# A change to a kernel

A Trainium2 kernel in raw Bass. Each change is traced through the code before it is run; then its result is given, and at the end why.

## The inputs

From the reference program:

~~~python
kernel_name = 'mk_gnn_resnorm_d4_gnn_r32_1d32cd'
~~~

The reference program's inputs, by name, type and shape:

~~~text
x: float32 [3125, 128]
src: int32 [50000]
dst: int32 [50000]
edge_attr_64: float32 [50000, 64]
edge_type_32: int32 [50000]
edge_type_8: int32 [50000]
edge_weight: float32 [50000]
node_type_16: int32 [3125]
L0_gnn_lin_neigh_w: float32 [3, 128, 128]
L0_gnn_lin_root_w: float32 [3, 128, 128]
L0_gnn_lin_root_b: float32 [3, 128]
L0_gnn_ln_w: float32 [3, 128]
L0_gnn_ln_b: float32 [3, 128]
L1_gnn_We1: float32 [64, 128]
L1_gnn_be1: float32 [128]
L1_gnn_We2: float32 [128, 128]
L1_gnn_be2: float32 [128]
L1_gnn_Wt: float32 [1, 128]
L1_gnn_bt: float32 [128]
L1_gnn_Wn1: float32 [256, 128]
L1_gnn_bn1: float32 [128]
L1_gnn_Wn2: float32 [128, 128]
L1_gnn_bn2: float32 [128]
L2_gnn_W1: float32 [8, 128, 128]
L2_gnn_Wl1: float32 [128, 128]
L2_gnn_b1: float32 [128]
L2_gnn_W2: float32 [8, 128, 128]
L2_gnn_Wl2: float32 [128, 128]
L2_gnn_b2: float32 [128]
L3_gnn_Wk: float32 [2, 16, 128, 128]
L3_gnn_Wq: float32 [2, 16, 128, 128]
L3_gnn_Wv: float32 [2, 16, 128, 128]
L3_gnn_Wa: float32 [2, 16, 128, 128]
L3_gnn_Watt: float32 [2, 8, 32, 16, 16]
L3_gnn_Wmsg: float32 [2, 8, 32, 16, 16]
L3_gnn_pri: float32 [2, 8, 32]
L3_gnn_skip: float32 [2, 16]
L3_gnn_ln_g: float32 [2, 128]
L3_gnn_ln_b: float32 [2, 128]
L3_gnn_ff_w: float32 [128, 128]
L3_gnn_ff_b: float32 [128]
~~~

## The kernel

This version passes the check below. Parts that the changes do not touch are left out, as marked.

~~~python
from contextlib import ExitStack
import itertools
import concourse.bass as bass
from concourse import mybir
ALU = mybir.AluOpType
ACT = mybir.ActivationFunctionType
AX = mybir.AxisListType
F32 = mybir.dt.float32
I32 = mybir.dt.int32
ds = bass.ds
P = 128
N = 3125
E = 50000
H = 128
NB = -(-N // P)
NP = NB * P
LAST = N - (NB - 1) * P
LAST_ROWS = 64
TABLE_NODES = (NB - 1) * P + LAST_ROWS
BANKS = -(-NB // 4)
U = 16
HALF = U // 2
QUADS = U // 4
TILES = 4 * -(-E // (4 * P))
STEPS = -(-(-(-E // P) + NB - 1) // U) * U
TRIPS = STEPS // U
ALL_QUADS = STEPS // 4
SHARE_TILES = 2 * 2 * ALL_QUADS
EDGE_TILES = -(-E // P)
TILE_QUADS = -(-EDGE_TILES // 4)
# ... lines 31 to 56 left out
        self.sem, self.base = sem, 0
    def at(self, count):
        return count + self.base
# ... lines 60 to 73 left out
def build(nc, A, out):
    ctx = ExitStack()
    with ctx:
        def sb(name, shape, dt=F32):
            return ctx.enter_context(nc.sbuf_tensor(name, shape, dt))
        def signal(name):
            return Signal(ctx.enter_context(nc.semaphore(name)))
        def dram(name, shape, dt=F32):
            return nc.dram_tensor(name, shape, dt, kind="Internal").ap()
        table = dram("table", [NP, H])
        table8 = dram("table8", [NP * R8, H])
        table32 = dram("table32", [TABLE_NODES * T32, 2 * H])
# ... lines 86 to 109 left out
        idx_s = sb("idx_s", [P, STEPS], I32)
        rsum = sb("rsum", [P, NB])
        deg = sb("deg", [P, NB])
        Xn = sb("Xn", [P, NB, H])
        Lx = sb("Lx", [P, NB, H])
        work = sb("work", [P, 3 * NP])
        XT, HF = work[:, 0:NP], work[:, 2 * NP:3 * NP]
        Hn = work[:, NP:2 * NP].rearrange("p (b f) -> p b f", f=H)
        deep = work[:, NP:NP + 4 * DEEP * P].rearrange("p (u e) -> p u e", e=P)
        link = sb("link", [P, GSTEPS * P + 1])
        grown = sb("grown", [1, 4, P])
        pos_i = sb("pos_i", [P, NB], I32)
        tile_type = sb("tile_type", [P, SORT_TILES], I32)
        onehot = sb("onehot", [P, U, P])
        red = sb("red", [P, 4, NB])
        wts = sb("wts", [P, 6, H])
        vecs = sb("vecs", [P, 16])
        bc = sb("bc", [P, 2, H])
        brow = sb("brow", [1, H])
        arena = sb("arena", [P, 23936])
        ring = arena[:, 23936 - RING * 2 * H:23936]
        arena_at = nc.sbuf_base - 4 * 23936
        ring_at = arena_at + 4 * (23936 - RING * 2 * H)
        ps = ctx.enter_context(nc.psum_tensor("ps", [P, 8, 512], F32))
        acc, misc = ps[:, 0:7, :], ps[:, 7, :]
        accf = acc.rearrange("p a b -> p (a b)")
        acc_nodes = accf[:, 0:NP].rearrange("p (b f) -> p b f", f=H)
        iota_ps, spare = misc[:, 0:P], accf[:, NP:NP + NB]
        quad_sums = misc[0:ALL_QUADS, :]
        loaded = signal("loaded")
        stored = signal("stored")
        consts = signal("consts")
        vdone = signal("vdone")
        pdone = signal("pdone")
        idx_ready = signal("idx_ready")
        placed = signal("placed")
        weights_in = signal("weights_in")
        fetched = signal("fetched")
        go = signal("go")
        gathered = [signal(f"gathered{u}") for u in range(U)]
        arrived = signal("arrived")
        onehot_ready = signal("onehot_ready")
        step_ready = signal("step_ready")
        quad_done = signal("quad_done")
        turned = signal("turned")
        evac = signal("evac")
        made = signal("made")
        copied = signal("copied")
        mixed = signal("mixed")
        centred = signal("centred")
        squared = signal("squared")
        varied = signal("varied")
        rooted = signal("rooted")
        scaled = signal("scaled")
        node_in = [signal(f"node_in{b}") for b in range(NB)]
        group_in = [signal(f"group_in{g}") for g in range(SORT_TILES // 4)]
        group_out = [signal(f"group_out{r}") for r in range(6)]
        rows_ready = signal("rows_ready")
        ring_in = [signal(f"ring_in{u}") for u in range(HALF)]
        ring_out = [signal(f"ring_out{u}") for u in range(U)]
        edge_out = [signal(f"edge_out{u}") for u in range(2)]
        row_in = [signal(f"row_in{r}") for r in range(QUADS)]
        cols_turned = signal("cols_turned")
        cols_copied = signal("cols_copied")
        cols_stored = signal("cols_stored")
        summed = signal("summed")
        totals_out = signal("totals_out")
        members_made = signal("members_made")
        produced = signal("produced")
        weighed = signal("weighed")
        paired = signal("paired")
        row_below, row_split = arena[0:CROWS, 0:NB], arena[0:CROWS, 32:32 + NB]
        rows_before = arena[:, 64:64 + NB]
        count_c, thr_c, base_c, dd_c = (arena[0:NB, 100 + r:101 + r] for r in range(4))
        split_below = arena[0:NB, 128:128 + CCOLS]
        count_d, base_d, dd_d = (arena[0:NB, 544 + 32 * r:544 + 32 * r + NB] for r in range(3))
        dd_w = arena[0:NB, 640:640 + P]
        reached = arena[0:NB, 1024:1024 + STEPS]
        split_rows, blk_ps, delta_ps = acc[0:NB, 5, 0:CCOLS], acc[:, 6, 0:STEPS], acc[:, 5, 0:STEPS]
        dst_i = Hn[0:CROWS, 0:4, :].rearrange("p a b -> p (a b)").bitcast(I32)[:, 0:CCOLS]
# ... lines 190 to 229 left out
        with nc.Block() as block:
# ... lines 231 to 290 left out
            def _(dve):
# ... lines 292 to 346 left out
                ch(dve.tensor_scalar(slot_f, tile_f, float(EDGE_TILES - 1), None, ALU.min))
                ch(dve.tensor_scalar(turn_f, slot_f, float(RING), None, ALU.is_ge))
                for r in range(2, -(-EDGE_TILES // RING)):
# ... lines 350 to 363 left out
                    cols = STEPS if f in (1, 4) else TILES
                    ch(dve.tensor_copy(dests[f][:, 0:cols], acc[:, f, 0:cols]))
                ch(dve.tensor_scalar(dv_s[:, :], dl_s[:, :], 1.0, None, ALU.add))
                ch(dve.tensor_tensor(dl_s[:, :], dl_s[:, :], blk128, ALU.subtract))
                ch(dve.scalar_tensor_tensor(valid, dl_s[:, :], 0.0, valid, ALU.is_ge, ALU.mult))
                ch(dve.scalar_tensor_tensor(valid, dl_s[:, :], float(P), valid, ALU.is_lt, ALU.mult))
                ch(dve.tensor_tensor(dv_s[:, :], dv_s[:, :], valid, ALU.mult))
                ch(dve.scalar_tensor_tensor(dl_s[:, :], dl_s[:, :], 1.0, valid, ALU.add, ALU.mult))
                ch(dve.tensor_scalar(dl_s[:, :], dl_s[:, :], 1.0, None, ALU.subtract))
                ch(dve.tensor_copy(idx_s[:, 0:TILES], src_s[:, 0:TILES]))
                ch.close()
        loaded.base, stored.base, consts.base, made.base, turned.base, mixed.base, copied.base = 16, 64, 10, 5, 9, 1, 1
        def onehots(dve, weight, after=None, iota=None, home=onehot):
            depth = home.shape[1] // 4
            if iota is None:
                iota = iota_row[:, :]
            else:
                ch = Chain(dve, vdone)
                ch(dve.tensor_copy(iota, iota_row[:, :]))
                ch.close()
            def body(i, first):
                for q in range(QUADS):
                    n = i * QUADS + q
                    j = i * U + 4 * q
                    at = 4 * (n % depth)
                    if n >= depth:
                        dve.wait_ge(quad_done.sem, quad_done.at(n - depth + 1))
                    if weight is None:
                        is_dst = dve.tensor_tensor(home[:, at:at + 4, :], iota.unsqueeze(1).to_broadcast([P, 4, P]),
                                                   dl_s[:, ds(j, 4)].unsqueeze(2).to_broadcast([P, 4, P]), ALU.is_equal)
                    else:
                        for c in range(4):
                            is_dst = dve.tensor_scalar(home[:, at + c, :], iota, dl_s[:, ds(j + c, 1)], weight[:, ds(j + c, 1)],
                                                       ALU.is_equal, ALU.mult)
                    is_dst.then_inc(onehot_ready.sem, 1)
                    if after is not None:
                        after(i, q, first)
            trips(dve, body)
        def gathers(pool, tab, width, freed, joins=None, rest=4):
            handed = [0]
            def hand_over(k):
                pool.wait_ge(gathered[k % U].sem, gathered[k % U].at(64 * (k // U) + 16 * min(4, EDGE_TILES - 4 * k)))
                if joins is not None:
                    joins(pool, k)
                pool.sem_inc(arrived.sem, 1)
            for t in range(EDGE_TILES):
                if t % 4 == 0 and t >= RING:
                    freed(pool, (t - RING + 3 + NB - 1) // 4)
# ... lines 412 to 421 stand in the diff
            regs, places = addresses(pe, blk_i[0:1, j:j + n], PSUM_AT, 0, (NB - 1) * P)
            return regs, [v // 4 for v in places]
        def step_slots(eng, j, n=U, behind=(0,)):
            regs, places = addresses(eng, slot_i[0:1, j:j + n], arena_at, 23936 - RING * 2 * H, 23936 - 2 * H)
            columns = [[(v + 4 * b) // 4 for v in places] for b in behind]
            return (regs, *columns)
        def step_need(eng, n):
            return eng.value_load(need_i[0:1, ds(n, 1)], min_val=1, max_val=TILE_QUADS)
        totals_sb = XT[0:ALL_QUADS, 1024:1536]
        by_quad = XT[0:ALL_QUADS, 0:STEPS].rearrange("p (c n) -> p c n", c=4)
        quad_block = XT[0:ALL_QUADS, 512:516]
        def quad_total(pe, n):
            mm = pe.matmul(quad_sums, picks[:, ALL_QUADS - n:2 * ALL_QUADS - n], deep[:, 4 * (n % DEEP):4 * (n % DEEP) + 4, :].rearrange("p c e -> p (c e)"),
                           start=(n == 0), stop=(n == ALL_QUADS - 1), skip_group_check=True)
            if n == ALL_QUADS - 1:
                mm.then_inc(summed.sem, 1)
        def take_totals(act):
            act.wait_ge(summed.sem, summed.at(1))
            act.activation(totals_sb, quad_sums, ACT.Copy).then_inc(totals_out.sem, 1)
        def add_totals(pe):
            pe.wait_ge(totals_out.sem, totals_out.at(1))
            for c in range(4):
                pe.matmul(spare, totals_sb[:, c * P:(c + 1) * P], members[0:ALL_QUADS, c, :], start=(c == 0), stop=(c == 3), skip_group_check=True)
        def quad_members(dve):
            ch = Chain(dve, vdone)
            ch(dve.tensor_tensor(by_quad, blk_i[0:ALL_QUADS, 0:STEPS].rearrange("p (n c) -> p c n", c=4),
                                 ident[0:ALL_QUADS, 0:ALL_QUADS].unsqueeze(1).to_broadcast([ALL_QUADS, 4, ALL_QUADS]), ALU.mult))
            ch(dve.tensor_reduce(quad_block, by_quad, AX.X, ALU.add))
            ch(dve.tensor_scalar(quad_block, quad_block, -float(PSUM_AT), 1.0 / (4 * P), ALU.add, ALU.mult))
            ch(dve.tensor_tensor(members[0:ALL_QUADS, :, :], iota_row[0:ALL_QUADS, 0:NB].unsqueeze(1).to_broadcast([ALL_QUADS, 4, NB]),
                                 quad_block.unsqueeze(2).to_broadcast([ALL_QUADS, 4, NB]), ALU.is_equal))
            dve.sem_inc(members_made.sem, 1)
            ch.close()
        def totals_over():
            summed.base += 1
            totals_out.base += 1
        def release_steps(dve, n):
            need = step_need(dve, n)
            dve.wait_ge(onehot_ready.sem, onehot_ready.at(n + 1))
            dve.wait_ge(arrived.sem, need + arrived.base)
            dve.sem_inc(step_ready.sem, 1)
        def quad_pass_over():
            onehot_ready.base += ALL_QUADS
            quad_done.base += ALL_QUADS
        def gather_pass_over():
            quad_pass_over()
            arrived.base += TILE_QUADS
            for k in range(TILE_QUADS):
                gathered[k % U].base += 16 * min(4, EDGE_TILES - 4 * k)
        def fill_rows(pe, row):
            for k in range(BANKS):
                a, b, blocks = span(k)
                if row is None:
                    pe.matmul(accf[:, a:b], ident[:, :], zeros[:, 0:b - a], start=True, stop=False, skip_group_check=True)
                else:
                    pe.matmul(accf[:, a:b].rearrange("p (b f) -> p b f", f=H), ones[0:1, :],
                              row.unsqueeze(1).to_broadcast([1, len(blocks), H]), start=True, stop=False, skip_group_check=True)
        def turn_nodes(pe, source, need):
            for k in range(BANKS):
                need(k)
                for b in span(k)[2]:
                    mm = pe.transpose(accf[:, b * P:(b + 1) * P],
                                      source[:, b, :] if len(source.shape) == 3 else source[:, b * P:(b + 1) * P], ident[:, :])
                mm.then_inc(turned.sem, 1)
        def normalise(ch, dve, src, dst):
            mean, var = red[:, 0, :], red[:, 1, :]
            def over(v):
                return v.unsqueeze(2).to_broadcast([P, NB, H])
            ch(dve.tensor_reduce(mean, src, AX.X, ALU.add))
            ch(dve.tensor_scalar(mean, mean, 1.0 / H, None, ALU.mult))
            dve.tensor_tensor(dst, src, over(mean), ALU.subtract).then_inc(centred.sem, 1)
            dve.wait_ge(squared.sem, squared.at(1))
            ch(dve.tensor_reduce(var, arena[:, 0:NP].rearrange("p (b f) -> p b f", f=H), AX.X, ALU.add))
            dve.tensor_scalar(var, var, 1.0 / H, EPS, ALU.mult, ALU.add).then_inc(varied.sem, 1)
            dve.wait_ge(rooted.sem, rooted.at(1))
            ch(dve.reciprocal(var, var))
            return dve.tensor_tensor(dst, dst, over(var), ALU.mult)
        def normalise_act(act, dst):
            act.wait_ge(centred.sem, centred.at(1))
            act.activation(arena[:, 0:NP], dst.rearrange("p b f -> p (b f)"), ACT.Square).then_inc(squared.sem, 1)
            act.wait_ge(varied.sem, varied.at(1))
            act.activation(red[:, 1, :], red[:, 1, :], ACT.Sqrt).then_inc(rooted.sem, 1)
        def normalised():
            for s in (centred, squared, varied, rooted):
                s.base += 1
        def residual_norm_phase(prepare=None):
            with nc.Block() as block:
                @block.scalar
                def _(act):
# ... lines 511 to 522 left out
        def table_phase(src, scale=1.0, bias=0.0, loads=(), w=None, row=None, index=None):
            with nc.Block() as block:
                @block.sync
                def _(sp):
                    load_phase_part(sp, loads)
                    if w is not None:
                        sp.wait_ge(copied.sem, copied.at(BANKS))
                        sp.dma_start(table.rearrange("(b p) f -> p b f", p=P),
# ... lines 531 to 542 left out
                                          row.unsqueeze(1).to_broadcast([1, len(blocks), H]), start=True, stop=False, skip_group_check=True)
                            for b in blocks:
                                mm = pe.matmul(accf[:, b * P:(b + 1) * P], XT[:, b * P:(b + 1) * P], w,
                                               start=(row is None), stop=True, skip_group_check=True)
                            mm.then_inc(made.sem, 1)
                @block.scalar
                def _(act):
                    act.wait_ge(loaded.sem, loaded.at(16 * len(loads)))
                    for k in range(BANKS):
                        a, b, _ = span(k)
                        act.wait_ge(turned.sem, turned.at(k + 1))
                        act.activation(XT[:, a:b], accf[:, a:b], ACT.Identity, scale=scale, bias=bias).then_inc(evac.sem, 1)
                @block.vector
                def _(dve):
                    ch = Chain(dve, vdone)
                    if index is not None:
                        ch(dve.scalar_tensor_tensor(w1_f, src_s[:, 0:TILES], float(index[1]), index[0][:, 0:TILES], ALU.mult, ALU.add))
                        ch(dve.tensor_copy(idx_s[:, 0:TILES], w1_f))
                    if w is not None:
                        for k in range(BANKS):
                            a, b, _ = span(k)
                            dve.wait_ge(made.sem, made.at(k + 1))
                            dve.tensor_copy(HF[:, a:b], accf[:, a:b]).then_inc(copied.sem, 1)
                    ch.close()
            loaded.base += 16 * len(loads)
            turned.base += BANKS
            evac.base += BANKS
            if w is not None:
                made.base += BANKS
                copied.base += BANKS
                stored.base += 16
        w1_f = arena[:, 7000:7000 + TILES]
        def aggregate_phase(tab, weight, root=None, row=None, sums=None, edges=None, ahead=None):
            with nc.Block() as block:
                @block.gpsimd
                def _(pool):
                    if ahead:
# ... lines 580 to 586 stand in the diff
                        ahead.vector(dve)
                    def then(i, q, first):
                        release_steps(dve, i * QUADS + q)
                        if edges:
                            edges.join(i, q, first)
                    onehots(dve, weight, then, iota=None if edges or sums else iota_ps, home=deep)
                    if sums:
                        quad_members(dve)
                    if edges:
                        edges.join_last(dve)
                @block.tensor
                def _(pe):
                    if ahead:
                        ahead.tensor(pe)
                    fill_rows(pe, row)
                    def root_product(b):
                        pe.matmul(accf[:, b * P:(b + 1) * P], XT[:, b * P:(b + 1) * P], root, start=False, stop=False, skip_group_check=True)
                    if edges:
                        pe.wait_ge(loaded.sem, loaded.at(16 * edges.LOADS))
                    def fetch(n):
                        if n >= ALL_QUADS:
                            return None
                        return step_blocks(pe, 4 * n, 8), step_slots(pe, 4 * n, 8)
                    held = [None]
                    def body(i, first):
                        if edges is None:
                            block_regs, blocks = step_blocks(pe, i * U)
                            slot_regs, slots = step_slots(pe, i * U)
                        elif first:
                            held[0] = fetch(0)
                        for u in range(U):
                            if u % 4 == 0:
                                if edges:
                                    edges.hidden(pe, i, u // 4, first)
                                if edges and u % 8 == 0:
                                    (block_regs, blocks), (slot_regs, slots) = held[0]
                                if sums:
# ... lines 624 to 626 left out
                            if u % 4 == 2 and edges:
                                if u % 8 == 2:
                                    held[0] = fetch(i * QUADS + u // 4 + 2)
                                edges.output(pe, i, u // 4, first)
                            o = deep[:, (i * U + u) % (4 * DEEP), :]
                            b, slot = (blocks[u % 8], slots[u % 8]) if edges else (blocks[u], slots[u])
# ... lines 633 to 638 left out
                            if edges and u % 8 == 7:
                                release(pe, block_regs + slot_regs)
                        if edges is None:
                            release(pe, block_regs + slot_regs)
                    trips(pe, body)
                    if edges:
                        edges.products_last(pe)
# ... lines 646 to 656 left out
                if edges:
                    @block.sync
                    def _(sp):
                        edges.transfers(sp)
                    @block.scalar
                    def _(act):
                        edges.activations(act)
# ... lines 664 to 669 left out
            if edges:
                edges.over()
# ... lines 672 to 846 left out
        def sp_table(sp):
            whole = table.rearrange("(b p) f -> p b f", p=P)
# ... lines 849 to 863 left out
        def act_squares(act, k, src, done, home=None):
            act.wait_ge(centred.sem, centred.at(done))
# ... lines 866 to 961 left out
                            for b in span(k)[2]:
                                inst = dve.scalar_tensor_tensor(Xn[:, b, :], Hn[:, b, :], red[:, 1, b:b + 1], Lx[:, b, :], ALU.mult, ALU.add)
                            ch(inst)
                            dve_mean(ch, dve, k, Xn, red)
                        dve_deviation(ch, dve, 2 * BANKS, 2)
                    for k in range(BANKS):
                        dve_scale(dve, k, src)
                        if last and k > 1:
                            dve_add_row(dve, k - 2, HF, lin_b[:, 0, :], k - 1, copied)
                    if last:
                        for k in range(BANKS - 2, BANKS):
                            dve_add_row(dve, k, HF, lin_b[:, 0, :], k + 1, copied)
                    else:
                        for k in range(BANKS):
                            dve_add_row(dve, k, root_v, lin_b[:, l + 1, :], BANKS + k + 1, None)
                    ch.close()
            loaded.base += 16 * len(loads)
            mixed.base += BANKS
            evac.base += BANKS
            scaled.base += BANKS
            for s in (centred, squared):
                s.base += BANKS * (2 if last else 1)
            for s in (varied, rooted):
                s.base += 2 if last else 1
            table_made(not last)
        first_level_phase()
        for l in range(L0):
            aggregate_phase(table, w_s, sums=(l == 0), edges=EdgeShare(l - 1) if l else None)
            level_phase(l)
        if STAGE >= 2:
            Wn2, bn2_bc = wts[:, 1, :], lin_b[:, 1, :]
            hidden = arena[:, 0:HALF * H].rearrange("p (r f) -> p r f", r=HALF)
            relu_h = arena[:, 2048:2048 + 4 * RELUS * H].rearrange("p (r f) -> p r f", r=4 * RELUS)
            with nc.Block() as block:
                @block.gpsimd
                def _(pool):
                    def freed(pool, n):
# ... lines 999 to 1005 stand in the diff
                    for k in range(TILE_QUADS):
                        if 4 * k >= RING:
                            sp.wait_ge(mixed.sem, mixed.at((4 * k - RING + 3 + NB - 1) // 4 + 1))
                        if k >= HALF:
                            sp.wait_ge(arrived.sem, arrived.at(k - HALF + 1))
                        sp.dma_start(pairs[:, 4 * k % RING:4 * k % RING + 4, H:2 * H],
                                     edge_part[4 * k:4 * k + 4, :, :].rearrange("t e f -> e t f")).then_inc(ring_in[k % HALF].sem, 16)
                @block.vector
                def _(dve):
                    def join(i, q, first):
                        if not (first and q < 2):
                            add(i * QUADS + q - 2, (q - 2) % QUADS, not (first and q < 4))
                    def add(n, q, reused):
                        r = 4 * (q % 2)
                        slot_regs, slots, partners = step_slots(dve, n * 4, 4, behind=(0, H))
                        dve.wait_ge(arrived.sem, step_need(dve, n) + arrived.base)
                        if reused:
                            dve.wait_ge(evac.sem, evac.at(n - 1))
                        for c in range(4):
                            sum_ = dve.tensor_tensor(hidden[:, r + c, :], arena[:, ds(slots[c], H)], arena[:, ds(partners[c], H)], ALU.add)
                        release(dve, slot_regs)
                        sum_.then_inc(mixed.sem, 1)
                    onehots(dve, None, join, home=deep)
                    for q in range(2, QUADS):
                        add(ALL_QUADS - QUADS + q, q, True)
                @block.scalar
                def _(act):
                    def body(i, first):
                        for q in range(QUADS):
                            n = i * QUADS + q
                            r = 4 * (q % 2)
                            act.wait_ge(mixed.sem, mixed.at(n + 1))
                            if n >= RELUS:
                                act.wait_ge(quad_done.sem, quad_done.at(n - RELUS + 1))
                            act.activation(relu_h[:, 4 * (n % RELUS):4 * (n % RELUS) + 4, :], hidden[:, r:r + 4, :], ACT.Relu).then_inc(evac.sem, 1)
                    trips(act, body)
                    take_totals(act)
                @block.tensor
                def _(pe):
# ... lines 1045 to 1049 left out
                    def body(i, first):
                        block_regs, blocks = step_blocks(pe, i * U)
                        for u in range(U):
# ... lines 1053 to 1057 left out
                            o, b = deep[:, (i * U + u) % (4 * DEEP), :], blocks[u]
                            mm = pe.matmul(accf[:, ds(b, P)], relu_h[:, (i * U + u) % (4 * RELUS), :], o,
# ... lines 1060 to 1204 left out
        if STAGE >= 3:
# ... lines 1206 to 1259 left out
            with nc.Block() as block:
# ... lines 1261 to 1298 left out
                def _(dve):
# ... lines 1300 to 1305 left out
                    ch(dve.tensor_copy(idx_s[:, 0:TILES], w1_f))
# ... lines 1307 to 1365 left out
        if STAGE >= 4:
# ... lines 1367 to 1396 left out
            vals = arena[:, 7600:7600 + U * H].rearrange("p (r f) -> p r f", r=U)
            msgs = arena[:, 9648:9648 + U * H].rearrange("p (r f) -> p r f", r=U)
# ... lines 1399 to 1409 left out
            def place_rows(pool, src, b):
                pool.indirect_dma_start(sorted_x, bass.IndirectOffsetOnAxis(ap=pos_i[:, b:b + 1], axis=0),
# ... lines 1412 to 1422 left out
            def by_type_phase(src, weights, sorted_y, layer=None, heard=False):
# ... lines 1424 to 1428 left out
                with nc.Block() as block:
# ... lines 1430 to 1452 left out
                    def _(pe):
                        regs = [pe.alloc_register(f"at_{next(loads)}") for n in range(SORT_TILES)]
                        for t in range(0, SORT_TILES, U):
                            part = regs[t:t + U]
# ... lines 1457 to 1526 left out
            def key_value_table_phase(columns):
                turned_cols = onehot[0:ALL_QUADS, 0:4, :].rearrange("p c e -> p (c e)")
                units = [(b, half, kv) for b in range(NB) for half in range(2) for kv in range(2)]
                with nc.Block() as block:
                    @block.gpsimd
                    def _(pool):
                        for b in range(NB):
                            pool.indirect_dma_start(kvq(b), None, sorted_kvq,
                                                    bass.IndirectOffsetOnAxis(ap=pos_i[:, b:b + 1], axis=0)).then_inc(node_in[b].sem, 16)
# ... lines 1536 to 1539 left out
                    def _(sp):
# ... lines 1541 to 1543 left out
                        for m in range(2 * NB):
# ... lines 1545 to 1548 left out
                            sp.dma_start(table32.rearrange("(n t) f -> n t f", t=T32)[b * P:b * P + rows, half * 16:(half + 1) * 16, :],
# ... lines 1550 to 1587 left out
                                act.wait_ge(turned.sem, turned.at(b + 1))
                                act.activation(key_ring[:, b % 2, :], ps[:, 0, 0:P], ACT.Copy).then_inc(rows_ready.sem, 1)
                            act.wait_ge(made.sem, made.at(n + 1))
                            if m >= 3 and kv == 0:
                                act.wait_ge(ring_out[m % 3].sem, ring_out[m % 3].at(16 * (m // 3)))
                            act.activation(rows32[:, m % 3, :, kv * H:kv * H + 64].rearrange("p t (g c) -> p g t c", g=2),
                                           ps[:, 4 * kv:4 * kv + 2, :].rearrange("p g (t c) -> p g t c", c=32), ACT.Copy).then_inc(evac.sem, 1)
                    @block.vector
                    def _(dve):
                        for n, (b, half, kv) in enumerate(units):
                            m = n // 2
                            if n % 4 == 0:
                                dve.wait_ge(turned.sem, turned.at(b + 1))
                                dve.tensor_copy(value_ring[:, b % 2, :], ps[:, 1, 0:P]).then_inc(scaled.sem, 1)
                            dve.wait_ge(made.sem, made.at(n + 1))
                            if m >= 3 and kv == 0:
                                dve.wait_ge(ring_out[m % 3].sem, ring_out[m % 3].at(16 * (m // 3)))
                            dve.tensor_copy(rows32[:, m % 3, :, kv * H + 64:(kv + 1) * H].rearrange("p t (g c) -> p g t c", g=2),
                                            ps[:, 4 * kv + 2:4 * kv + 4, :].rearrange("p g (t c) -> p g t c", c=32)).then_inc(copied.sem, 1)
                for s in (turned, rows_ready, scaled):
                    s.base += NB
                for s in (made, evac, copied):
                    s.base += len(units)
                for s in node_in:
                    s.base += 16
                for r in range(3):
                    ring_out[r].base += 16 * len(range(r, 2 * NB, 3))
            def score_phase():
                AHEAD = 7
                cols_ring = onehot[:, :, :].rearrange("p (r c) e -> p r (c e)", c=4)
                across_ring = deep.rearrange("p (r c) e -> p r (c e)", c=4)
                with nc.Block() as block:
                    @block.gpsimd
                    def _(pool):
                        stored_quads = [-1]
                        def freed(pool, n):
                            pool.wait_ge(mixed.sem, mixed.at(n + 1))
# ... lines 1625 to 1631 stand in the diff
                            for q in range(QUADS):
                                n = i * QUADS + q
                                if not first:
                                    sp.wait_ge(ring_out[q].sem, ring_out[q].at(64 * i))
                                slot_regs, slots = step_slots(sp, n * 4, 4, behind=(H,))
                                for s in slots:
                                    sp.lower_ap(arena[:, ds(s, H)])
                                sp.wait_ge(arrived.sem, step_need(sp, n) + arrived.base)
                                for c in range(4):
                                    sp.dma_start(values[ds(n * 4 + c, 1), :, :].rearrange("a e f -> (a e) f"),
                                                 arena[:, ds(slots[c], H)]).then_inc(ring_out[q].sem, 16)
                                release(sp, slot_regs)
                        trips(sp, body)
                        for q in range(QUADS):
                            sp.wait_ge(ring_out[q].sem, ring_out[q].at(64 * TRIPS))
                    @block.scalar
                    def _(act):
                        for n in range(ALL_QUADS):
                            if n >= QUADS:
                                act.wait_ge(onehot_ready.sem, onehot_ready.at(n - QUADS + 1))
                            act.dma_start(cols_ring[:, n % QUADS, :], col_rows[n, :].partition_broadcast(P)).then_inc(row_in[n % QUADS].sem, 16)
                    @block.vector
                    def _(dve):
                        def across(n):
                            dve.wait_ge(row_in[n % QUADS].sem, row_in[n % QUADS].at(16 * (n // QUADS + 1)))
                            if n >= DEEP:
                                dve.wait_ge(made.sem, made.at(n - DEEP + 1))
                            dve.tensor_scalar(across_ring[:, n % DEEP, :], cols_ring[:, n % QUADS, :], node_no[:, 0:1], None,
                                              ALU.is_equal).then_inc(onehot_ready.sem, 1)
                        def multiply(n):
                            slot_regs, slots = step_slots(dve, n * 4, 4)
                            dve.wait_ge(arrived.sem, step_need(dve, n) + arrived.base)
                            dve.wait_ge(made.sem, made.at(n + 1))
                            if n >= 2:
                                dve.wait_ge(copied.sem, copied.at(n - 1))
                            for c in range(4):
                                product = dve.tensor_tensor(prod[:, n % 2, c, :], arena[:, ds(slots[c], H)], ps[:, n % 8, c * P:(c + 1) * P], ALU.mult)
                            product.then_inc(mixed.sem, 1)
                            release(dve, slot_regs)
                        def reduce(n):
                            dve.wait_ge(mixed.sem, mixed.at(n + 1))
                            dve.tensor_reduce(score[:, 4 * n:4 * n + 4, :].rearrange("p s h -> p (s h)"),
                                              prod[:, n % 2, :, :].rearrange("p s (h o) -> p (s h) o", o=HS), AX.X, ALU.add).then_inc(copied.sem, 1)
                        for n in range(AHEAD):
                            across(n)
                        for n in range(ALL_QUADS):
                            if n + AHEAD < ALL_QUADS:
                                across(n + AHEAD)
                            multiply(n)
                            if n > 0:
                                reduce(n - 1)
                        reduce(ALL_QUADS - 1)
                    @block.tensor
                    def _(pe):
                        Qn_flat = Qn.rearrange("p b f -> p (b f)")
                        for n in range(ALL_QUADS):
                            if n % QUADS == 0:
                                block_regs, blocks = step_blocks(pe, n * 4)
                                for b in blocks:
                                    pe.lower_ap(Qn_flat[:, ds(b, P)])
                            pe.wait_ge(onehot_ready.sem, onehot_ready.at(n + 1))
                            if n >= 8:
                                pe.wait_ge(mixed.sem, mixed.at(n - 7))
                            for c, b in enumerate(blocks[n % QUADS * 4:n % QUADS * 4 + 4]):
                                mm = pe.matmul(ps[:, n % 8, c * P:(c + 1) * P], across_ring[:, n % DEEP, c * P:(c + 1) * P],
                                               Qn_flat[:, ds(b, P)], start=True, stop=True)
                            mm.then_inc(made.sem, 1)
                            if n % QUADS == QUADS - 1:
                                release(pe, block_regs)
                onehot_ready.base += ALL_QUADS
                arrived.base += TILE_QUADS
                for q in range(TILE_QUADS):
                    gathered[q % U].base += 16 * min(4, EDGE_TILES - 4 * q)
                for s in row_in:
                    s.base += 16 * TRIPS
                for s in (mixed, made, copied):
                    s.base += ALL_QUADS
                for s in ring_out[0:QUADS]:
                    s.base += 64 * TRIPS
            def softmax_phase():
                wide = arena[:, 14256:14256 + STEPS * HEADS].rearrange("p (g x) -> p g x", g=GSTEPS)
                with nc.Block() as block:
                    @block.vector
                    def _(dve):
                        ch = Chain(dve, vdone)
                        for g0, g1 in ((0, 12), (12, GSTEPS)):
                            dve.tensor_tensor(wide.rearrange("p g (c h) -> p g c h", h=HEADS)[:, g0:g1, :, :],
                                              score.rearrange("p (c g) h -> p g c h", g=GSTEPS)[:, g0:g1, :, :],
                                              keep[:, :].rearrange("p (c g) -> p g c", g=GSTEPS)[:, g0:g1, :].unsqueeze(3).to_broadcast([P, g1 - g0, CHUNKS, HEADS]),
                                              ALU.min).then_inc(mixed.sem, 1)
                        dve.wait_ge(turned.sem, turned.at(7))
                        turned_scores = accf[:, 0:LINKS]
                        rev = slice(None, None, -1)
                        out_f = rows[:, 4, :].rearrange("p (c h) -> p h c", h=HEADS)
                        out_b = rows[:, 5, :].rearrange("p (c h) -> p h c", h=HEADS)
                        in_f = rows[:, 2, :].rearrange("p (h c) -> p h c", h=HEADS)
                        in_b = rows[:, 3, :].rearrange("p (h c) -> p h c", h=HEADS)
                        def scan_f(links, first, op, data=scan_in):
                            return dve.tensor_tensor_scan(ahead, links[:, 0:LINKS], data, first, ALU.min, op)
                        def scan_b(links, first, op, data=scan_in):
                            return dve.tensor_tensor_scan(behind[:, rev], links[:, 1:LINKS + 1][:, rev], data[:, rev], first, ALU.min, op)
                        def carries(whole, none, op):
                            ch(dve.tensor_copy(rows[:, 0, :].rearrange("p (h c) -> p h c", h=HEADS), misc[0:1, P:2 * P].rearrange("p (c h) -> p h c", h=HEADS)))
                            ch(dve.tensor_copy(rows[:, 1, :].rearrange("p (h c) -> p h c", h=HEADS),
                                               misc[0:1, 2 * P:3 * P].rearrange("p (c h) -> p h c", h=HEADS)[:, :, rev]))
                            for r in range(2):
                                ch(dve.tensor_tensor_scan(rows[:, 2 + r, :], whole[:, r, :], rows[:, r, :], none, ALU.min, op))
                                ch(dve.memset(rows[:, 4 + r, :], none))
                            ch(dve.tensor_copy(out_f[:, :, 1:CHUNKS], in_f[:, :, 0:CHUNKS - 1]))
                            dve.tensor_copy(out_b[:, :, rev][:, :, 1:CHUNKS], in_b[:, :, 0:CHUNKS - 1]).then_inc(copied.sem, 1)
                        ch(scan_f(link, -BIG, ALU.max, turned_scores))
                        scan_b(link, -BIG, ALU.max, turned_scores).then_inc(copied.sem, 1)
                        ch(dve.tensor_scalar(join, link[:, :], TINY, None, ALU.max))
# ... lines 1745 to 1802 left out
            def message_phase():
                with nc.Block() as block:
                    @block.sync
                    def _(sp):
                        def body(i, first):
                            for q in range(QUADS):
                                if not first:
                                    sp.wait_ge(mixed.sem, mixed.at(i * QUADS + q - 3))
                                sp.dma_start(vals[:, 4 * q:4 * q + 4, :],
                                             values[ds(i * U + 4 * q, 4), :, :].rearrange("a e f -> e a f")).then_inc(ring_in[q].sem, 16)
                        trips(sp, body)
                    @block.scalar
                    def _(act):
                        def body(i, first):
                            for q in (1, 3):
# ... lines 1818 to 1820 left out
                                for c in range(4):
                                    act.activation(apart[:, q // 2, c, :], iota_row[:, :], ACT.Square, scale=-1.0,
                                                   bias=dl_s[:, ds(i * U + 4 * q + c, 1)]).then_inc(squared.sem, 1)
# ... lines 1824 to 1827 left out
                    def _(dve):
                        def body(i, first):
                            for q in range(QUADS):
                                n = i * QUADS + q
                                j = i * U + 4 * q
# ... lines 1833 to 1844 left out
                    def _(pe):
                        fill_rows(pe, None)
                        def body(i, first):
                            block_regs, blocks = step_blocks(pe, i * U)
# ... lines 1849 to 1868 left out
            for l in range(2):
                kvq_weights = [[A["L3_gnn_Wk"][n], A["L3_gnn_Wv"][n], A["L3_gnn_Wq"][n]] for n in range(2)]
                if l == 0:
                    with nc.Block() as block:
# ... lines 1873 to 1892 left out
                        def _(dve):
# ... lines 1894 to 1903 left out
                            ch(dve.tensor_copy(idx_s[:, 0:TILES], w1_f))
# ... lines 1905 to 1915 left out
                with nc.Block() as block:
# ... lines 1917 to 1920 left out
                    def _(pool):
                        for b in range(NB):
                            pool.indirect_dma_start(hf_nodes[:, b, :], None, sorted_a,
                                                    bass.IndirectOffsetOnAxis(ap=pos_i[:, b:b + 1], axis=0)).then_inc(node_in[b].sem, 16)
# ... lines 1925 to 2045 left out
def kernel(**inputs):
# ... lines 2047 to 2050 left out
    ints = np.stack([a["src"], a["dst"], a["edge_type_32"], a["edge_type_8"]], axis=1)
# ... lines 2052 to 2085 left out
~~~

## The check

Each version is built for the chip and then run in the instruction-level simulator with its race detector on. The run must end, and the outputs must be finite and agree with the reference within bounds. A version can fail by a data race, a semaphore race, a deadlock, NaN or inf, wrong values, a read of memory that it has not written, or a refusal by the build. The simulator fills memory that was never written with NaN and refuses most reads of bytes that still belong to an earlier tile.

## Change 1, to the kernel above

~~~diff
--- before.py
+++ after.py
@@ -412,10 +412,12 @@
                 pool.indirect_dma_start(ring[:, ds(t % RING * 2 * H, width)], None, tab,
                                         bass.IndirectOffsetOnAxis(ap=idx_s[:, t:t + 1], axis=0)).then_inc(gathered[t // 4 % U].sem, 16)
                 if t % 4 == 3:
-                    done = t // 4 + 1
-                    for k in range(handed[0], done if done % rest == 0 else done - 1):
-                        hand_over(k)
-                        handed[0] = k + 1
+                    k = t // 4
+                    if k > 0:
+                        hand_over(k - 1)
+                        handed[0] = k
+                    if (k + 1) % rest == 0:
+                        pool.wait_ge(gathered[k % U].sem, gathered[k % U].at(64 * (k // U) + 48))
             for k in range(handed[0], TILE_QUADS):
                 hand_over(k)
         def step_blocks(pe, j, n=U):
@@ -580,7 +582,7 @@
                         ahead.gpsimd(pool)
                     def freed(pool, n):
                         pool.wait_ge(quad_done.sem, quad_done.at(n + 1))
-                    gathers(pool, tab, H, freed, rest=2 if edges else 4)
+                    gathers(pool, tab, H, freed, rest=1 if edges else 2)
                 @block.vector
                 def _(dve):
                     if ahead:
@@ -999,7 +1001,7 @@
                         pool.wait_ge(mixed.sem, mixed.at(n + 1))
                     def joins(pool, k):
                         pool.wait_ge(ring_in[k % HALF].sem, ring_in[k % HALF].at(16 * (k // HALF + 1)))
-                    gathers(pool, table, H, freed, joins, rest=4)
+                    gathers(pool, table, H, freed, joins, rest=2)
                 @block.sync
                 def _(sp):
                     pairs = ring.rearrange("p (r c) -> p r c", c=2 * H)
@@ -1625,7 +1627,7 @@
                             for m in range(stored_quads[0] + 1, n + 1):
                                 pool.wait_ge(ring_out[m % QUADS].sem, ring_out[m % QUADS].at(64 * (m // QUADS + 1)))
                             stored_quads[0] = n
-                        gathers(pool, table32, 2 * H, freed, rest=4)
+                        gathers(pool, table32, 2 * H, freed, rest=2)
                     @block.sync
                     def _(sp):
                         def body(i, first):
~~~

### Trace

1. The hunks in order.
- Hunk 1, in `gathers`: the hand-over after a full quad of four tiles now covers only quad `k - 1`. Every `rest` quads, a new wait on `gathered[k % U]` at `64 * (k // U) + 48` follows. It touches `gathered`, `arrived` and `handed`.
- Hunk 2, in `aggregate_phase`: `rest` goes from 2/4 to 1/2.
- Hunk 3, in the phase that adds `hidden` rows: `rest` goes from 4 to 2, with `joins` on `ring_in`.
- Hunk 4, in `score_phase`: `rest` goes from 4 to 2, with gathers of width 2H.
- No buffer, bank, shape or index changes.

2. Constants. E = 50000, so `EDGE_TILES` = 391, `TILE_QUADS` = 98 and `TILES` = 392. E/P + NB - 1 gives 391 + 24 = 415, rounded up to 416, so `STEPS` = 416, `TRIPS` = 26 and `ALL_QUADS` = 104. U = 16 gives sixteen `gathered` semaphores. The value of `RING` is in the left-out lines.

3. Hand-over bookkeeping. At t = 3, k = 0, so nothing is handed. At t = 7, k = 1, `hand_over(0)` runs and `handed[0]` becomes 1. A middle trip is t = 203, k = 50: `hand_over(49)` runs and `handed[0]` is 50. The last full quad ends at t = 387, k = 96: `hand_over(95)` runs and `handed[0]` is 96. Tiles 388 to 390 follow without reaching t % 4 == 3. The closing loop hands over 96 and 97. In total 98 increments of `arrived` are made, each once and in order, which matches `arrived.base += TILE_QUADS`.

4. Do the full-quad waits still cover the data? `hand_over(k)` waits for `64 * (k // U) + 16 * min(4, EDGE_TILES - 4 * k)`. For k = 0 that is 64; for k = 17 it is 128; for k = 97 it is 384 + 48 = 432, because only three tiles exist there. The sum of increments on slot 1 is six quads of 64 plus 48 = 432, which is what `gather_pass_over` adds to the base. Consumers wait on `arrived`, so no reader sees a ring slot early.

5. Can a semaphore carry two quads at once? Quad 16 reuses `gathered[0]`. Its first gather is issued at t = 64. By then `hand_over(14)` has run at t = 63, and `hand_over(0)` ran at t = 7. Quad 0 had fully reached 64 before any increment of quad 16 could occur. Reuse between quads is therefore ordered.

6. Can the later hand-over deadlock with `freed`? Before quad k is issued, `arrived` now stands at k - 1. In the old text, a k that did not follow a rest boundary also met `freed` with `arrived` at k - 1, since `done - 1` was the bound. The call asks for step quad n = (4k - RING + 27) // 4. A step's tile number never exceeds its step number, so step quad n needs at most n + 1 tile quads. The condition is n + 1 <= k - 1, or n <= k - 2. It depends only on `RING`: 36 or more gives n <= k - 3. `RING` is not printed, but the arena has room for it (RING * 256 of 23936 floats), and this lag of one was already met at most k. Nothing printed closes a cycle.

7. `joins` in hunk 3. `hand_over(k - 1)` waits on `ring_in[(k - 1) % HALF]`. The sync engine issues DMA k - 1 after `arrived` reaches k - HALF, that is k - 8, and after `mixed` for the same freed step quad. By then `arrived` has passed k - 8. No cycle appears. The extra lag delays work without changing these orders.

8. The new wait. For `rest` = 1 and k = 0, the gathers of tiles 0, 1, 2 and 3 have each been issued with `.then_inc(gathered[0].sem, 16)`. No wait stands between them: `freed` runs only for t >= RING, and only at t % 4 == 0. Then comes `pool.wait_ge(gathered[0].sem, 48)`. The four DMAs together raise the semaphore to 64. Which increments bring it to 48?

9. Does the queue decide that? If the gathers completed in issue order, 48 would mean tiles 0, 1 and 2. The Trainium skill's page on DMA says that a DMA's increments come from up to 16 SDMA engines that finish independently, and that nothing orders DMAs across the 16 engines. It adds that with DMAs in flight sharing a semaphore, later DMAs' early completions can fill the count of an earlier one. So 48 can be met by tiles 0, 1, 3, or by 1, 2, 3, or by twelve engine increments from each of the four. The wait has no unique set of increments behind it.

10. Does some later line repair the ambiguity? The full wait for 64 comes in the next quad's `hand_over`, after the ambiguous wait has executed. It protects the data, but it does not order tile 3's increment against the wait for 48. The increment may land before or after that wait. On `gathered`, the old code waited only at a full quad's total, where all increments issued so far are needed.

11. How do nearby lines treat this? `node_in[b]` gives each indirect gather of node rows its own semaphore. `ring_out[q]` with `64 * i` waits for all four stores. `row_in[n % QUADS]` allows one load in flight per semaphore, held back by `onehot_ready`. All wait at a total with no spare increment in flight, so the new +48 is the odd one. Issue from one Pool queue is not an order of completion.

12. Frequency. With `rest` = 2 the first such wait is at k = 1, on `gathered[1]` at 48. At k = 49 it is on the same semaphore at 64 * 3 + 48 = 240. With `rest` = 1 it is at each full quad, up to k = 96 at 64 * 6 + 48 = 432 on slot 0. The first aggregate call has `edges=None`, hence `rest` = 2. There the fault is met at t = 7, after `hand_over(0)`. The four gathers of tiles 4 to 7 are in flight.

13. Weighing. Data arrival, bases and ring reuse hold, and no deadlock is shown. The wait at +48 acts only as a throttle and guards no data, so values would stay right. It is still a wait that different increments can meet, present on every schedule from the first gather pass. The forecast is that the race detector reports a semaphore race there. The remaining doubt is whether it treats one Pool queue's gathers as completing in order.

Verdict before the run: it fails with a semaphore race (chance of passing: 13 in 100).

### Result

The version failed with a semaphore race.

~~~text
SemaphoreRace: Pool (I-514) waits for semaphore $111 gathered1 >= 48, which can be met by Pool (I-500) (incremented it to 16), Pool (I-503) (incremented it to 32), Pool (I-506) (incremented it to 48) and also by Pool (I-503) (incremented it to 32), Pool (I-506) (incremented it to 48), Pool (I-509) (incremented it to 64): on hardware the wait may pass after either.
~~~

## Trying a fix

Steps 8 to 12 found this fault. `gathered1` >= 48 is the throttle at k = 1: I-500, I-503, I-506 and I-509 are tiles 4 to 7, and I-514 waits with all 64 pending. The patch moves the wait ahead of the fourth gather, which keeps one in flight.

~~~diff
--- before.py
+++ after.py
@@ -412,11 +412,10 @@
                 pool.indirect_dma_start(ring[:, ds(t % RING * 2 * H, width)], None, tab,
                                         bass.IndirectOffsetOnAxis(ap=idx_s[:, t:t + 1], axis=0)).then_inc(gathered[t // 4 % U].sem, 16)
-                if t % 4 == 3:
-                    k = t // 4
-                    if k > 0:
-                        hand_over(k - 1)
-                        handed[0] = k
-                    if (k + 1) % rest == 0:
-                        pool.wait_ge(gathered[k % U].sem, gathered[k % U].at(64 * (k // U) + 48))
+                k = t // 4
+                if t % 4 == 2 and (k + 1) % rest == 0:
+                    pool.wait_ge(gathered[k % U].sem, gathered[k % U].at(64 * (k // U) + 48))
+                if t % 4 == 3 and k > 0:
+                    hand_over(k - 1)
+                    handed[0] = k
             for k in range(handed[0], TILE_QUADS):
                 hand_over(k)
~~~

At the moved wait only three gathers of the quad are issued, so 48 needs all of them, and the fourth increment is ordered after the wait. Quad 97 meets it at t = 390 with 384 + 48 = 432, its full total, so it ends. Hand-overs still number 98 in order. The remaining risk is the lag of one against `freed` and `RING`, which rests on left-out lines, but the old code met the same lag. Chance of passing: 90 in 100.

The patched version passed the check.

The pass confirms that 48 is safe once the fourth gather is issued after the wait; the patched version was not run on a chip. The patch cures the ambiguity and keeps the throttle, the later hand-over and the new `rest` values. It gives up the overlap of a quad's first three gathers with its fourth where the wait falls. It also adds a wait at quad 97, already at its full total. No run tested a hunk alone.

## Why change 1 failed

The message gives the deciding rule: a wait may not be satisfiable by different sets of increments. The ground is on the Trainium skill's DMA page, as step 9 says. Before the change, each wait that `gathers` makes on `gathered` stood at the total of all increments issued on it so far.

On a chip the early wait could pass after different mixtures of the engines' increments, since the engines finish independently. It guards no data, because `arrived` rises only after `hand_over` has waited for the quad's full total.

The trace in hindsight. The forecast was right. Steps 8, 9 and 12 decided the case and hold: step 12 placed the first occurrence at the semaphore and value that the message names. The result settles the doubt in step 13: the checker does not take one Pool queue's gathers as completing in order. The no-deadlock view in step 6 rested partly on `RING`, which is not printed; the patched version keeps the same hand-over lag and passed. No second fault showed.

To carry over. When a change adds a wait for a count on a shared semaphore, find each increment that the wait does not count. Such an increment is safe when it is ordered after the wait, or after the increments that the wait counts. If it is ordered after neither, wait for the total of all increments issued, or issue the DMAs left out of the wait after it, or give them a semaphore of their own, with every full wait and base update split to match.
